# A change to a kernel

A Trainium2 kernel in raw Bass. Each change is traced through the code before it is run; then its result is given, and at the end why.

## The inputs

From the reference program:

~~~python
kernel_name = 'mk_adaln_attn_ffn_d1_seqx_r8_3b5f33'
~~~

The reference program's inputs, by name, type and shape:

~~~text
x: float32 [32, 128, 128]
cond_512: float32 [32, 64]
L0_cond_weight: float32 [128, 128]
L0_cond_bias: float32 [128]
L0_cond_affine_w: float32 [128, 64]
L0_cond_affine_b: float32 [128]
L0_attn_Wq: float32 [128, 1024]
L0_attn_Wk: float32 [128, 256]
L0_attn_Wv: float32 [128, 256]
L0_attn_Wpost: float32 [1024, 128]
L0_cond2_k_aff_w: float32 [128, 64]
L0_cond2_k_aff_b: float32 [128]
L0_cond2_k_w: float32 [128, 128]
L0_cond2_k_b: float32 [128]
L0_cond2_o_aff_w: float32 [128, 64]
L0_cond2_o_aff_b: float32 [128]
L0_cond2_o_w: float32 [128, 128]
L0_cond2_o_b: float32 [128]
L0_ffn_gate_w: float32 [8, 128]
L0_ffn_W1: float32 [8, 128, 128]
L0_ffn_b1: float32 [8, 128]
L0_ffn_W2: float32 [8, 128, 128]
L0_ffn_b2: float32 [8, 128]
~~~

## The kernel

This version passes the check below. Parts that the changes do not touch are left out, as marked.

~~~python
from contextlib import ExitStack
import numpy as np
import concourse.bass as bass
from concourse import mybir
F32 = mybir.dt.float32
BF16 = mybir.dt.bfloat16
I32 = mybir.dt.int32
ALU = mybir.AluOpType
ACT = mybir.ActivationFunctionType
AX = mybir.AxisListType
P = 128
BATCH = 32
TOKENS = BATCH * P
COND = 64
GROUPS, HPG, KEY = 4, 4, 64
HEADS = GROUPS * HPG
CHUNKS = HEADS * KEY // P
MH, MD = 16, 8
SHIFTS = MH // 2 + 1
EXPERTS = 8
CAP = int(1.25 * TOKENS / EXPERTS)
QUAD = 4
QUADS = BATCH // QUAD
CLAMP = 256.0
EPS = 1e-8
KEY_SCALE = 1.0 / KEY ** 0.5
MIX_SCALE = 1.0 / MD ** 0.5
EARLY, RECENT = range(BATCH - QUAD), range(BATCH - QUAD, BATCH)
LOOP_FROM, LOOP_TO = 4, BATCH - 2
def build(nc, xT, condT, aff_wT, aff_b, mod_wT, mod_b, wq, wk, wv, wpost, gate_wT,
          w1, b1T, w2, b2, out):
    ctx = ExitStack()
    with ctx:
        def sb(name, shape, dt=F32):
            return ctx.enter_context(nc.sbuf_tensor(name, shape, dt))
        def pb(name, shape, dt=F32):
            return ctx.enter_context(nc.psum_tensor(name, shape, dt))
        def sem(name):
            return ctx.enter_context(nc.semaphore(name))
        x_all = sb("x_all", [P, TOKENS])
        tok_all = sb("tok_all", [P, TOKENS])
        acc_all = sb("acc_all", [P, BATCH, P])
        logits = sb("logits", [P, BATCH, EXPERTS])
        ident = sb("ident", [P, P])
# ... lines 45 to 55 left out
        gate_sb = sb("gate_sb", [P, EXPERTS])
# ... lines 57 to 60 left out
        style = sb("style", [P, 3, BATCH])
        demod = sb("demod", [P, 3, BATCH])
# ... lines 63 to 76 left out
        row_max = sb("row_max", [P, P])
        neg_max = sb("neg_max", [P, P], BF16)
        prob = sb("prob", [P, 2, HPG, P])
        recip_den = sb("recip_den", [P, 2, HPG])
        att = sb("att", [P, HEADS, KEY])
        attT = sb("attT", [P, CHUNKS, P])
        x1T = sb("x1T", [P, P])
        x1s = sb("x1s", [P, P])
        kxT = sb("kxT", [P, P])
        kx2 = sb("kx2", [P, 2, 2 * P])
        pair = sb("pair", [P, SHIFTS, P])
        score = sb("score", [P, MH, 2 * MH])
        h_max = sb("h_max", [P, MH])
# ... lines 90 to 92 left out
        h_rden = sb("h_rden", [P, MH])
        mix_lo = sb("mix_lo", [P, MH // 2, P])
        mix_hi = sb("mix_hi", [P, MH // 2, P])
        mix_sum = sb("mix_sum", [P, P])
        mix = sb("mix", [P, P])
        mixT = sb("mixT", [P, P])
        tokT = sb("tokT", [P, P])
        r_max = sb("r_max", [P, BATCH])
        r_key = sb("r_key", [P, BATCH])
        gates = sb("gates", [P, BATCH, EXPERTS])
        rest = sb("rest", [P, BATCH, EXPERTS])
        cand = sb("cand", [P, BATCH, EXPERTS])
        first = sb("first", [P, BATCH, EXPERTS])
# ... lines 106 to 121 left out
        w2_run = sb("w2_run", [P, EXPERTS, P])
        gate_run = sb("gate_run", [P, EXPERTS, BATCH])
        bank_s = pb("bank_s", [P, HPG, P])
        bank_t = [pb(f"bank_t{i}", [P, HPG, P]) for i in range(2)]
        bank_a = [pb(f"bank_a{i}", [P, 512]) for i in range(2)]
        misc = [pb(f"misc{i}", [P, QUAD, P]) for i in range(3)]
        bank_e = [bank_s, misc[2]]
        bank_b = [b[:, :].rearrange("p (t f) -> p t f", f=P) for b in bank_a] + [misc[0][:, :, :], misc[1][:, :, :]]
        def att_bank(g):
            return bank_a[g % 2][:, 0:HPG * (KEY + 1)].rearrange("p (w e) -> p w e", e=KEY + 1)
        s_ld_mod, s_ld_modw, s_ld_x0, s_ld_x, s_ld_qkv = (sem("ld_mod"), sem("ld_modw"), sem("ld_x0"),
                                                         sem("ld_x"), sem("ld_qkv"))
        s_ld_post, s_ld_ffn = sem("ld_post"), sem("ld_ffn")
        s_out = sem("out_written")
        s_const, s_blank, s_zero = sem("const"), sem("blank"), sem("zero")
# ... lines 137 to 141 left out
        s_s_mm, s_max, s_t_mm, s_prob = sem("s_mm"), sem("max"), sem("t_mm"), sem("prob")
        s_av_mm, s_rden, s_att = sem("av_mm"), sem("rden"), sem("att")
        s_neg_mm, s_neg = sem("neg_mm"), sem("neg")
        s_attT_mm, s_attT = sem("attT_mm"), sem("attT")
        s_post_mm, s_x1T, s_x1s, s_kx_mm, s_kxT = sem("post_mm"), sem("x1T"), sem("x1s"), sem("kx_mm"), sem("kxT")
        s_kxn_mm, s_kx2, s_x1n_mm, s_x1n = sem("kxn_mm"), sem("kx2"), sem("x1n_mm"), sem("x1n")
        s_pair, s_score, s_twice, s_mirror = sem("pair"), sem("score"), sem("twice"), sem("mirror")
        s_hmax, s_shifted, s_weight = sem("hmax"), sem("shifted"), sem("weight")
        s_hden, s_hrden, s_lo, s_hi = sem("hden"), sem("hrden"), sem("lo"), sem("hi")
        s_msum, s_mix, s_mixT_mm, s_mixT = sem("msum"), sem("mix"), sem("mixT_mm"), sem("mixT")
        s_o_mm, s_tok, s_tok_kept, s_log_mm, s_log = (sem("o_mm"), sem("tok"), sem("tok_kept"),
                                                      sem("log_mm"), sem("log"))
        s_rt, s_rt_exp, s_cnt_mm, s_gT_mm, s_gT = sem("rt"), sem("rt_exp"), sem("cnt_mm"), sem("gT_mm"), sem("gT")
        s_b2_mm, s_b2 = sem("b2_mm"), sem("b2")
        s_gate_now, s_w2_now, s_b1 = sem("gate_now"), sem("w2_now"), sem("b1")
        s_w1, s_h_mm, s_h, s_e_mm = sem("w1"), sem("h_mm"), sem("h"), sem("e_mm")
        s_e = sem("e")
        ROUTE_STEPS = {}
        def n(b):
            return b + 1
        def need(eng, s, v):
            if not (isinstance(v, int) and v <= 0):
                eng.wait_ge(s, v)
        def has(b):
            return not isinstance(b, int) or 0 <= b < BATCH
        def bank_users(bank, s):
            a, c, h, d = s + 1, s - 1, s - 2, s - 3
            return ((("q0", a, [(s_q, 2 * a + 1)]), ("q1", a, [(s_q, 2 * a + 2)]),
                     ("kv", a, [(s_v, n(a)), (s_k, 4 * n(a))]), ("y", a + 1, [(s_y_raw, n(a + 1))])),
                    (("att0", c, [(s_attT, 2 * c + 1)]), ("neg", s, [(s_neg, n(s))]), ("kx", c, [(s_kxT, n(c))]),
                     ("kxn", c, [(s_kx2, n(c))]), ("o", d, [(s_tok, n(d))])),
                    (("att1", c, [(s_attT, 2 * c + 2)]), ("post", c, [(s_x1T, n(c))]), ("mix", d, [(s_mixT, n(d))]),
                     ("x1n", c, [(s_x1n, n(c))]), ("log", d, [(s_log, n(d))])))[bank]
        def bank_free(eng, bank, s, use):
            now = bank_users(bank, s)
            at = [u[0] for u in now].index(use)
            for _, b, readers in (*reversed(now[:at]), *reversed(bank_users(bank, s - 1))):
                if has(b):
                    for sm, v in readers:
                        eng.wait_ge(sm, v)
                    return
        def slots(eng, slot):
            for s in range(-2, LOOP_FROM):
                slot(s, s % 2)
            with eng.Fori(LOOP_FROM // 2, LOOP_TO // 2) as two:
                slot(two * 2, 0)
                slot(two * 2 + 1, 1)
            for s in range(LOOP_TO, BATCH + 3):
                slot(s, s % 2)
        def late(s):
            return isinstance(s, int) and s > BATCH
        def col(b):
            return bass.ds(b * P, P)
        block = ctx.enter_context(nc.Block())
        @block.vector
        def _(dve):
            V = nc.vector
            V.memset(ones[:, :], 1.0).then_inc(s_zero, 1)
            V.memset(b2_rows[:, :, :], 0.0).then_inc(s_zero, 1)
            V.memset(k_pad[:, :, :, :, :], 0.0).then_inc(s_zero, 1)
            V.memset(v1[:, :, :, :], 1.0).then_inc(s_zero, 1)
            V.memset(row_max[:, :], 0.0).then_inc(s_zero, 1)
            dve.wait_ge(s_ld_modw, 16)
            V.tensor_tensor(modw_sq[:, :, :], modw_sb[:, :, :], modw_sb[:, :, :], ALU.mult).then_inc(s_sq, 1)
            dve.wait_ge(s_style, 3)
            V.tensor_tensor(style_sq[:, :, :], style[:, :, :], style[:, :, :], ALU.mult).then_inc(s_sq, 1)
            dve.wait_ge(s_power_mm, 1)
            V.tensor_scalar(power[:, :, :], misc[1][:, 0, 0:3 * BATCH].rearrange("p (m b) -> p m b", m=3),
                            EPS, None, ALU.add).then_inc(s_power, 1)
            dve.wait_ge(s_root, 1)
            V.reciprocal(inv_root[:, :, :], root[:, :, :]).then_inc(s_demod, 1)
# ... lines 213 to 221 left out
            def group_max(s, g):
                dve.wait_ge(s_s_mm, 4 * s + g + 1)
                need(dve, s_neg_mm, n(s - 1))
                V.tensor_reduce(row_max[:, HPG * g:HPG * (g + 1)], bank_s[:, :, :], AX.X,
                                ALU.max).then_inc(s_max, 1)
            def invert(s, g):
                dve.wait_ge(s_av_mm, 4 * s + g + 1)
                need(dve, s_att, 4 * s + g - 1)
                V.reciprocal(recip_den[:, g % 2, :].unsqueeze(2), att_bank(g)[:, :, KEY:KEY + 1]).then_inc(s_rden, 1)
            def normalise(s, g):
                need(dve, s_attT_mm, 2 * n(s - 1))
                dve.wait_ge(s_rden, 4 * s + g + 1)
                V.tensor_tensor(att[:, HPG * g:HPG * (g + 1), :], att_bank(g)[:, :, 0:KEY],
                                recip_den[:, g % 2, :].unsqueeze(2).to_broadcast([P, HPG, KEY]),
                                ALU.mult).then_inc(s_att, 1)
            steps = [0]
            def step(ins):
                steps[0] += 1
                ins.then_inc(s_rt, 1)
                dve.wait_ge(s_rt, steps[0])
                return steps[0]
            def over_e(t):
                return t.unsqueeze(2).to_broadcast([P, t.shape[1], EXPERTS])
            def over_t(t, tiles=range(BATCH)):
                return t[:, :].unsqueeze(1).to_broadcast([P, len(tiles), EXPERTS])
            def part(t, tiles):
                return t[:, tiles[0]:tiles[-1] + 1]
            def first_choice(tiles):
                lg, rs, cd, fi = (part(t, tiles) for t in (logits, rest, cand, first))
                top, key_ = part(r_max, tiles), part(r_key, tiles)
                step(V.tensor_reduce(top, lg, AX.X, ALU.max))
                ROUTE_STEPS["exp", tiles[0]] = step(V.tensor_tensor(rs, lg, over_e(top), ALU.subtract))
                step(V.scalar_tensor_tensor(out=cd, in0=rs, scalar=0.0, in1=over_t(rank8, tiles),
                                            op0=ALU.is_equal, op1=ALU.mult))
                step(V.tensor_reduce(key_, cd, AX.X, ALU.max))
                step(V.tensor_tensor(fi, over_t(rank8, tiles), over_e(key_), ALU.is_equal))
            def second_choice(tiles, exps):
                rs, cd, fi, ch, gt = (part(t, tiles) for t in (rest, cand, first, chosen, gates))
                top, key_ = part(r_max, tiles), part(r_key, tiles)
                dve.wait_ge(s_rt_exp, exps)
                step(V.scalar_tensor_tensor(out=rs, in0=fi, scalar=-2.0, in1=gt, op0=ALU.mult, op1=ALU.add))
                step(V.tensor_reduce(top, rs, AX.X, ALU.max))
                step(V.tensor_tensor(cd, rs, over_e(top), ALU.is_equal))
                step(V.tensor_tensor(cd, cd, over_t(rank8, tiles), ALU.mult))
                step(V.tensor_reduce(key_, cd, AX.X, ALU.max))
                step(V.tensor_tensor(ch, over_t(rank8, tiles), over_e(key_), ALU.is_equal))
                step(V.tensor_tensor(ch, ch, fi, ALU.add))
            def slot(s, j):
                a, c, h, d = s + 1, s - 1, s - 2, s - 3
                A, B, C, H, D = has(a), has(s), has(c), has(h), has(d)
# ... lines 272 to 274 left out
                if A:
                    dve.wait_ge(s_yT, n(a))
                    V.tensor_tensor(x_all[:, col(a)], x_all[:, col(a)], yT[:, :], ALU.add).then_inc(s_xy, 1)
                if D:
                    dve.wait_ge(s_weight, n(d))
# ... lines 280 to 284 left out
                if D:
                    V.tensor_reduce(h_den[:, :], weight[:, jd, :, :].rearrange("p r h -> p h r"), AX.X,
                                    ALU.add).then_inc(s_hden, 1)
                    dve.wait_ge(s_lo, 4 * d + 1)
                    V.tensor_tensor(mix_lo[:, 0:4, :], mix_lo[:, 0:4, :], mix_lo[:, 4:8, :], ALU.add).then_inc(s_lo, 1)
                if C:
                    dve.wait_ge(s_post_mm, n(c))
                    dve.wait_ge(s_xy, n(c))
                    need(dve, s_x1n_mm, n(c - 1))
                    need(dve, s_x1s, n(c - 1))
                    V.tensor_tensor(x1T[:, :], misc[2][:, 0, :], x_all[:, col(c)], ALU.add).then_inc(s_x1T, 1)
                if D:
                    dve.wait_ge(s_hden, n(d))
                    V.reciprocal(h_rden[:, :], h_den[:, :]).then_inc(s_hrden, 1)
                    dve.wait_ge(s_lo, 4 * d + 2)
                    V.tensor_tensor(mix_lo[:, 0:2, :], mix_lo[:, 0:2, :], mix_lo[:, 2:4, :], ALU.add).then_inc(s_lo, 1)
                    dve.wait_ge(s_lo, 4 * d + 3)
                    V.tensor_tensor(mix_lo[:, 0, :], mix_lo[:, 0, :], mix_lo[:, 1, :], ALU.add).then_inc(s_lo, 1)
                def mixed():
                    if D:
                        dve.wait_ge(s_lo, 4 * d + 4)
                        dve.wait_ge(s_hi, 4 * d + 4)
                        V.tensor_tensor(mix_sum[:, :], mix_lo[:, 0, :], mix_hi[:, 0, :], ALU.add).then_inc(s_msum, 1)
                        dve.wait_ge(s_hrden, n(d))
                        dve.wait_ge(s_msum, n(d))
                        need(dve, s_mixT_mm, n(d - 1))
                        V.tensor_tensor(mix[:, :].rearrange("p (h e) -> p h e", e=MD),
                                        mix_sum[:, :].rearrange("p (h e) -> p h e", e=MD),
                                        h_rden[:, :].unsqueeze(2).to_broadcast([P, MH, MD]), ALU.mult).then_inc(s_mix, 1)
                def head_scores():
                    if H:
                        dve.wait_ge(s_pair, n(h))
                        need(dve, s_shifted, n(h - 1))
                        V.tensor_reduce(score[:, 0:SHIFTS, 0:MH], pair[:, :, :].rearrange("p r (h e) -> p r h e", e=MD),
                                        AX.X, ALU.add).then_inc(s_score, 1)
                    if H:
                        dve.wait_ge(s_score, n(h))
                        V.tensor_copy(score[:, 1:MH // 2, MH:2 * MH], score[:, 1:MH // 2, 0:MH]).then_inc(s_twice, 1)
                    if H:
                        dve.wait_ge(s_twice, n(h))
                        top = MH // 2 - 1
                        V.tensor_copy(score[:, SHIFTS:MH, 0:MH],
                                      bass.AP(score, top * (2 * MH - 1) + MH,
                                              [[2 * MH * MH, P], [-(2 * MH - 1), top], [1, MH]])).then_inc(s_mirror, 1)
                    if H:
                        dve.wait_ge(s_mirror, n(h))
                        V.tensor_reduce(h_max[:, :], score[:, :, 0:MH].rearrange("p r h -> p h r"), AX.X,
                                        ALU.max).then_inc(s_hmax, 1)
                    if H:
                        dve.wait_ge(s_hmax, n(h))
                        need(dve, s_weight, n(h - 1))
                        V.tensor_tensor(shifted[:, :, :], score[:, :, 0:MH],
                                        h_max[:, :].unsqueeze(1).to_broadcast([P, MH, MH]),
                                        ALU.subtract).then_inc(s_shifted, 1)
                if late(s):
                    head_scores()
                    mixed()
                    if s == BATCH + 1:
                        dve.wait_ge(s_log, len(EARLY))
                        dve.wait_ge(s_const, 3)
                        first_choice(EARLY)
                    else:
                        second_choice(EARLY, 1)
                else:
                    mixed()
# ... lines 350 to 376 left out
                    V.tensor_scalar(yT[:, :], y_raw[:, :], CLAMP, -CLAMP, ALU.min, ALU.max).then_inc(s_yT, 1)
                if B:
                    invert(s, 3)
                if B:
                    normalise(s, 3)
            slots(dve, slot)
            dve.wait_ge(s_log, BATCH)
            first_choice(RECENT)
            second_choice(RECENT, 2)
            ROUTE_STEPS["count"] = step(V.tensor_reduce(count[:, :], chosen[:, :, :].rearrange("p t e -> p e t"),
                                                        AX.X, ALU.add))
            step(V.tensor_reduce(r_key[:, :], gates[:, :, :], AX.X, ALU.add))
            step(V.reciprocal(r_max[:, :], r_key[:, :]))
# ... lines 390 to 404 left out
            ROUTE_STEPS["order"] = step(V.tensor_copy(order[:, :], order_f[:, :]))
            step(V.tensor_reduce(kept[:, :], keep[:, :], AX.X, ALU.add))
            step(V.tensor_scalar(n_run[:, 0:1], kept[:, :], 2.0, None, ALU.max))
            ROUTE_STEPS["n"] = step(V.tensor_scalar(n_run[:, 1:2], kept[:, :], -1.0, 1.0, ALU.add, ALU.max))
            V.memset(r_key[:, :], 0.0).then_inc(s_e, 2 * QUAD)
            runs = dve.value_load(n_run[0:1, 0:1], min_val=2, max_val=EXPERTS - 1)
            for q in range(QUADS):
                dve.wait_ge(s_b2_mm, q + 1)
                t = acc_all[:, q * QUAD:(q + 1) * QUAD, :]
                V.tensor_tensor(t, t, bank_b[q % len(bank_b)], ALU.add).then_inc(s_b2, 1)
            dve.wait_ge(s_b2, QUADS)
            with dve.Fori(0, runs) as k:
                with dve.Fori(0, QUADS // 2) as two:
                    q = two * 2
                    for i in range(2):
                        dve.wait_ge(s_gate_now, k + 1)
                        dve.wait_ge(s_e_mm, k * QUADS + q + i + 1)
                        for t in range(QUAD):
                            tile = (q + i) * QUAD + t
                            row = acc_all[:, bass.ds(tile, 1), :].rearrange("p a f -> p (a f)")
                            gate = gate_run[:, :, :].rearrange("p k t -> p (k t)")[:, bass.ds(k * BATCH + tile, 1)]
                            V.scalar_tensor_tensor(out=row, in0=bank_e[i][:, t, :], scalar=gate, in1=row,
                                                   op0=ALU.mult, op1=ALU.add).then_inc(s_e, 1)
        @block.sync
        def _(sp):
# ... lines 430 to 456 left out
        def _(pe):
# ... lines 458 to 471 left out
            def scores(s, j, g):
                need(pe, s_max, 4 * s + g)
                for i in range(2):
                    last = mm(bank_s[:, 2 * i:2 * i + 2, :], q16[:, j, 2 * g + i, :],
                              k16[:, j, g, :, :], start=(i == 0), stop=True, skip_group_check=True)
                last.then_inc(s_s_mm, 1)
            def scores_t(s, j, g):
                need(pe, s_prob, 4 * s + g - 1)
                for par in range(2):
                    mm(bank_t[g % 2][:, par:HPG:2, :], k_pad[:, j, g, par, :],
                       qT[:, j, 2 * g:2 * g + 2, :], start=(par == 0), stop=False, skip_group_check=True)
                for w in range(HPG):
                    last = mm(bank_t[g % 2][:, w, :], pick[:, HPG * g + w, :], neg_max[:, :],
                              start=False, stop=True, skip_group_check=True)
                last.then_inc(s_t_mm, 1)
            def attend(s, j, g):
                pe.wait_ge(s_prob, 4 * s + g + 1)
                need(pe, s_att, 4 * s + g - 1)
                for w in range(HPG):
                    last = mm(att_bank(g)[:, w, :], prob[:, g % 2, w, :], v1[:, j, g, :],
                              start=(w == 0), stop=True, skip_group_check=True)
                last.then_inc(s_av_mm, 1)
            def queries(b, half):
                for c in range(4 * half, 4 * half + 4):
                    last = mm(misc[0][:, c % 4, :], wq_sb[:, c * P:(c + 1) * P], yT[:, :],
                              start=(c % 4 == 0), stop=True, skip_group_check=True)
                last.then_inc(s_q_mm, 1)
            def att_transpose(b, half):
                pe.wait_ge(s_att, 4 * b + 2 * half + 2)
                for c in range(4 * half, 4 * half + 4):
                    last = nc.tensor.transpose(misc[1 + half][:, c % 4, :],
                                               att[:, 2 * c:2 * c + 2, :].rearrange("p h e -> p (h e)"),
                                               ident[:, :])
                last.then_inc(s_attT_mm, 1)
            def slot(s, j):
                a, c, h, d = s + 1, s - 1, s - 2, s - 3
                A, B, C, H, D = has(a), has(s), has(c), has(h), has(d)
                ja = 1 - j
                if C:
                    bank_free(pe, 1, s, "att0")
                    att_transpose(c, 0)
                if B:
                    scores(s, j, 3)
                if C:
                    bank_free(pe, 2, s, "att1")
# ... lines 517 to 520 left out
                if B:
                    bank_free(pe, 1, s, "neg")
                    pe.wait_ge(s_max, 4 * s + 4)
                    nc.tensor.transpose(misc[1][:, 0, :], row_max[:, :], ident[:, :]).then_inc(s_neg_mm, 1)
                if C:
                    if isinstance(s, int) and c == 0:
                        pe.wait_ge(s_ld_post, 32)
                    pe.wait_ge(s_attT, 2 * n(c))
                    for k in range(CHUNKS):
                        last = mm(misc[2][:, 0, :], wpost_sb[:, k, :], attT[:, k, :],
                                  start=(k == 0), stop=(k == CHUNKS - 1))
                    last.then_inc(s_post_mm, 1)
                if B:
                    pe.wait_ge(s_neg, n(s))
                    scores_t(s, j, 0)
                if A:
                    bank_free(pe, 0, s, "q1")
                    queries(a, 1)
                if C:
                    bank_free(pe, 1, s, "kx")
                    pe.wait_ge(s_x1s, n(c))
                    mm(misc[1][:, 0, :], modw_sb[:, 1, :], x1s[:, :], start=True, stop=True).then_inc(s_kx_mm, 1)
                if B:
                    scores_t(s, j, 1)
                if C:
                    pe.wait_ge(s_kxT, n(c))
                    nc.tensor.transpose(misc[1][:, 0, :], kxT[:, :], ident[:, :]).then_inc(s_kxn_mm, 1)
                if D:
                    bank_free(pe, 2, s, "mix")
                    pe.wait_ge(s_mix, n(d))
                    nc.tensor.transpose(misc[2][:, 0, :], mix[:, :], ident[:, :]).then_inc(s_mixT_mm, 1)
                if A:
                    bank_free(pe, 0, s, "kv")
                    for i in range(2):
                        mm(misc[0][:, i, :], wk_sb[:, i * P:(i + 1) * P], yT[:, :],
                           start=(i == 0), stop=True, skip_group_check=True)
                    mm(misc[0][:, 2:4, :].rearrange("p a f -> p (a f)"), yT[:, :], wv_sb[:, :], start=False,
                       stop=True, skip_group_check=True).then_inc(s_kv_mm, 1)
                if B:
                    attend(s, j, 0)
                if C:
                    bank_free(pe, 2, s, "x1n")
                    nc.tensor.transpose(misc[2][:, 0, :], x1T[:, :], ident[:, :]).then_inc(s_x1n_mm, 1)
                if D:
                    bank_free(pe, 1, s, "o")
                    pe.wait_ge(s_mixT, n(d))
                    mm(misc[1][:, 0, :], modw_sb[:, 2, :], mixT[:, :], start=True, stop=True).then_inc(s_o_mm, 1)
                if B:
                    scores_t(s, j, 2)
                if B:
                    attend(s, j, 1)
                if A:
                    pe.wait_ge(s_q16, n(a))
                    pe.wait_ge(s_k16, n(a))
                    scores(a, ja, 0)
                if B:
                    scores_t(s, j, 3)
                if A:
                    scores(a, ja, 1)
                if B:
                    attend(s, j, 2)
                if A:
                    scores(a, ja, 2)
                if has(a + 1):
                    bank_free(pe, 0, s, "y")
                    pe.wait_ge(s_xs, n(a + 1))
                    mm(misc[0][:, 0, :], modw_sb[:, 0, :], xs[:, j, :], start=True, stop=True).then_inc(s_y_mm, 1)
                if B:
                    attend(s, j, 3)
                if D:
                    bank_free(pe, 2, s, "log")
                    pe.wait_ge(s_tok, n(d))
                    mm(misc[2][:, 0, 0:EXPERTS], tokT[:, :], gate_sb[:, :], start=True, stop=True).then_inc(s_log_mm, 1)
            slots(pe, slot)
            pe.wait_ge(s_log, BATCH)
            pe.wait_ge(s_rt, ROUTE_STEPS["count"])
            mm(misc[0][:, 0, 0:EXPERTS], ones[:, :], count[:, :], start=True, stop=True).then_inc(s_cnt_mm, 1)
            pe.wait_ge(s_rt, ROUTE_STEPS["gates"])
            for i in range(2):
                src = gates[:, i * 16:(i + 1) * 16, :].rearrange("p t e -> p (t e)")
                last = nc.tensor.transpose(misc[1][:, i, :], src, ident[:, :])
            last.then_inc(s_gT_mm, 1)
            pe.wait_ge(s_gT, 1)
            pe.wait_ge(s_ld_ffn, 16 * (3 + P // EXPERTS))
            for q in range(QUADS):
                need(pe, s_b2, q - len(bank_b) + 1)
                i = q * QUAD
                mm(bank_b[q % len(bank_b)], gatesT[:, i // 16, :],
                   b2_rows[:, i % 16:i % 16 + QUAD, :],
                   start=True, stop=True).then_inc(s_b2_mm, 1)
            def hidden(q, i):
                mm(bank_t[i][:, :, :], w1_now[:, :], tok_all[:, bass.ds(q * QUAD * P, QUAD * P)],
                   start=True, stop=True).then_inc(s_h_mm, 1)
            def output(k, q, i):
                pe.wait_ge(s_w2_now, k + 1)
                pe.wait_ge(s_h, k * QUADS + q + 1)
                pe.wait_ge(s_e, (k * QUADS + q + 1) * QUAD)
                for t in range(QUAD):
                    last = mm(bank_e[i][:, t, :], hT[:, i, t * P:(t + 1) * P],
                              w2_run[:, bass.ds(k, 1), :].rearrange("p a f -> p (a f)"),
                              start=(t == 0), stop=True, skip_group_check=True)
                last.then_inc(s_e_mm, 1)
            pe.wait_ge(s_tok_kept, BATCH)
            pe.wait_ge(s_rt, ROUTE_STEPS["n"])
            runs = pe.value_load(n_run[0:1, 0:1], min_val=2, max_val=EXPERTS - 1)
            pe.wait_ge(s_w1, 1)
            hidden(0, 0)
            hidden(1, 1)
            with pe.Fori(0, runs) as k:
# ... lines 630 to 639 left out
        def _(act):
            def f(out_, in_, func=ACT.Copy, **kw):
                return nc.scalar.activation(out_, in_, func, **kw)
# ... lines 643 to 650 left out
            act.wait_ge(s_demod, 5)
            act.wait_ge(s_zero, 5)
            def exp_scores(s, g):
                act.wait_ge(s_t_mm, 4 * s + g + 1)
                need(act, s_av_mm, 4 * s + g - 1)
                f(prob[:, g % 2, :, :], bank_t[g % 2][:, :, :], ACT.Exp, scale=KEY_SCALE).then_inc(s_prob, 1)
            def copy_q(b, j, half):
                act.wait_ge(s_q_mm, 2 * b + half + 1)
                need(act, s_t_mm, 4 * n(b - 2))
                need(act, s_q16, n(b - 2))
                f(qT[:, j, 4 * half:4 * half + 4, :], misc[0][:, :, :]).then_inc(s_q, 1)
            def copy_att(b, half):
                need(act, s_post_mm, n(b - 1))
                act.wait_ge(s_attT_mm, 2 * b + half + 1)
                f(attT[:, 4 * half:4 * half + 4, :], misc[1 + half][:, :, :]).then_inc(s_attT, 1)
            def route_exp(tiles):
                act.wait_ge(s_rt, ROUTE_STEPS["exp", tiles[0]])
                f(gates[:, tiles[0]:tiles[-1] + 1, :], rest[:, tiles[0]:tiles[-1] + 1, :], ACT.Exp).then_inc(s_rt_exp, 1)
            def slot(s, j):
                a, c, h, d = s + 1, s - 1, s - 2, s - 3
                A, B, C, H, D = has(a), has(s), has(c), has(h), has(d)
                ja, jc, jh, jd = 1 - j, 1 - j, j, 1 - j
                def head_weights():
                    if H:
                        act.wait_ge(s_shifted, n(h))
                        need(act, s_mix, n(h - 2))
                        need(act, s_hi, 4 * n(h - 2))
                        f(weight[:, jh, :, :], shifted[:, :, :], ACT.Exp, scale=MIX_SCALE).then_inc(s_weight, 1)
                if isinstance(s, int) and s == BATCH + 2:
                    route_exp(EARLY)
                if late(s):
                    head_weights()
                if C:
                    copy_att(c, 0)
                    copy_att(c, 1)
                if A:
                    copy_q(a, ja, 0)
                if B:
                    act.wait_ge(s_neg_mm, n(s))
                    need(act, s_t_mm, 4 * n(s - 1))
                    f(neg_max[:, :], misc[1][:, 0, :], scale=-1.0).then_inc(s_neg, 1)
                if C:
                    act.wait_ge(s_x1T, n(c))
                    need(act, s_kx_mm, n(c - 1))
                    act.wait_ge(s_demod, 5)
                    f(x1s[:, :], x1T[:, :], scale=style[:, 1, bass.ds(c, 1)]).then_inc(s_x1s, 1)
                if B:
                    exp_scores(s, 0)
                if A:
                    copy_q(a, ja, 1)
                if C:
                    act.wait_ge(s_kx_mm, n(c))
# ... lines 703 to 733 left out
                if A:
                    need(act, s_av_mm, 4 * n(a - 2))
                    f(v1[:, ja, :, 0:KEY],
                      misc[0][:, 2:4, :].rearrange("p a (g e) -> p (a g) e", e=KEY)).then_inc(s_v, 1)
                if B:
                    exp_scores(s, 2)
                if C:
                    act.wait_ge(s_x1n_mm, n(c))
                    act.wait_ge(s_zero, 5)
                    f(acc_all[:, bass.ds(c, 1), :].rearrange("p a f -> p (a f)"),
                      misc[2][:, 0, :]).then_inc(s_x1n, 1)
                if D:
                    act.wait_ge(s_o_mm, n(d))
                    need(act, s_log_mm, n(d - 1))
                    need(act, s_tok_kept, n(d - 1))
                    act.wait_ge(s_demod, 5)
                    f(tokT[:, :], misc[1][:, 0, :], ACT.Identity, scale=demod[:, 2, bass.ds(d, 1)],
                      bias=modb_sb[:, 2:3]).then_inc(s_tok, 1)
                if B:
                    exp_scores(s, 3)
                if has(a + 1):
                    act.wait_ge(s_y_mm, n(a + 1))
                    need(act, s_yT, n(a))
                    act.wait_ge(s_demod, 5)
                    f(y_raw[:, :], misc[0][:, 0, :], ACT.Identity, scale=demod[:, 0, bass.ds(a + 1, 1)],
                      bias=modb_sb[:, 0:1]).then_inc(s_y_raw, 1)
                if D:
                    act.wait_ge(s_log_mm, n(d))
                    act.wait_ge(s_ld_mod, 64)
                    f(logits[:, bass.ds(d, 1), :].rearrange("p a e -> p (a e)"),
                      misc[2][:, 0, 0:EXPERTS]).then_inc(s_log, 1)
            slots(act, slot)
            route_exp(RECENT)
            act.wait_ge(s_gT_mm, 1)
            f(gatesT[:, :, :], misc[1][:, 0:2, :]).then_inc(s_gT, 1)
            def set_expert(k, e):
                f(gate_run[:, bass.ds(k, 1), :].rearrange("p a t -> p (a t)"),
                  gates[:, :, bass.ds(e, 1)].rearrange("p t a -> p (t a)")).then_inc(s_gate_now, 1)
                f(w2_run[:, bass.ds(k, 1), :], w2_sb[:, bass.ds(e, 1), :]).then_inc(s_w2_now, 1)
            def set_hidden(e):
                f(b1_now[:, :], b1_sb[:, bass.ds(e, 1)]).then_inc(s_b1, 1)
                f(w1_now[:, :], w1_sb[:, bass.ds(e, 1), :].rearrange("p a f -> p (a f)")).then_inc(s_w1, 1)
            def relu(count, i):
                act.wait_ge(s_h_mm, count)
                f(hT[:, i, :], bank_t[i][:, :, :].rearrange("p t f -> p (t f)"), ACT.Relu,
                  bias=b1_now[:, :]).then_inc(s_h, 1)
# ... lines 780 to 788 left out
            with act.Fori(0, runs) as k:
                e = act.value_load(order[0:1, bass.ds(k + 1, 1)], min_val=0, max_val=EXPERTS - 1)
                set_expert(k + 1, e)
                with act.Fori(0, QUADS // 2 - 1) as two:
                    for i in range(2):
                        relu(k * QUADS + two * 2 + (3 + i), i)
                act.wait_ge(s_h, k * QUADS + QUADS)
                act.wait_ge(s_demod, 5)
                set_hidden(e)
# ... lines 798 to 801 left out
        def _(pool):
            G = nc.gpsimd
            G.memset(ident[:, :], 0.0).then_inc(s_blank, 1)
            G.memset(pick[:, :, :], 0.0).then_inc(s_blank, 1)
            pool.wait_ge(s_blank, 2)
            G.affine_select(out=ident[:, :], in_=ident[:, :], compare_op=ALU.not_equal, fill=1.0, base=0,
                            pattern=[[-1, P]], channel_multiplier=1).then_inc(s_const, 1)
            G.affine_select(out=pick[:, :, :], in_=pick[:, :, :], compare_op=ALU.not_equal, fill=1.0, base=0,
                            pattern=[[-1, HEADS], [0, P]], channel_multiplier=1).then_inc(s_const, 1)
            pool.wait_ge(s_style, 3)
            def keep_tokens(b):
                pool.wait_ge(s_tok, n(b))
                pool.wait_ge(s_ld_x0, 16)
                G.tensor_copy(tok_all[:, col(b)], tokT[:, :]).then_inc(s_tok_kept, 1)
            def slot(s, j):
                a, c, h, d = s + 1, s - 1, s - 2, s - 3
                A, B, C, H, D = has(a), has(s), has(c), has(h), has(d)
                ja, jc, jh, jd = 1 - j, 1 - j, j, 1 - j
                def xs_of(b, jb):
                    need(pool, s_y_mm, n(b - 2))
                    pool.wait_ge(s_style, 3)
                    G.tensor_tensor(xs[:, jb, :], x_all[:, col(b)],
                                    style[:, 0, bass.ds(b, 1)].to_broadcast([P, P]), ALU.mult).then_inc(s_xs, 1)
                if D:
                    pool.wait_ge(s_weight, n(d))
                    need(pool, s_msum, n(d - 1))
                    G.tensor_tensor(mix_hi[:, :, :].rearrange("p r (h e) -> p r h e", e=MD),
                                    weight[:, jd, MH // 2:MH, :].unsqueeze(3).to_broadcast([P, MH // 2, MH, MD]),
                                    bass.AP(kx2, jd * 2 * P + MD * MH // 2,
                                            [[4 * P, P], [MD, MH // 2], [MD, MH], [1, MD]]),
                                    ALU.mult).then_inc(s_hi, 1)
                    for i, r in enumerate((4, 2, 1)):
                        pool.wait_ge(s_hi, 4 * d + i + 1)
                        G.tensor_tensor(mix_hi[:, 0:r, :], mix_hi[:, 0:r, :], mix_hi[:, r:2 * r, :],
                                        ALU.add).then_inc(s_hi, 1)
                if isinstance(s, int) and s == BATCH + 2:
                    keep_tokens(d - 1)
                if C:
                    pool.wait_ge(s_kx2, n(c))
                    need(pool, s_score, n(c - 1))
                    G.tensor_tensor(pair[:, :, :],
                                    bass.AP(kx2, jc * 2 * P, [[4 * P, P], [0, SHIFTS], [1, P]]),
                                    bass.AP(kx2, jc * 2 * P, [[4 * P, P], [MD, SHIFTS], [1, P]]),
                                    ALU.mult).then_inc(s_pair, 1)
                if isinstance(s, int) and s == -2:
                    pool.wait_ge(s_ld_x0, 16)
                if isinstance(s, int) and s + 2 == QUAD:
                    pool.wait_ge(s_ld_x, 32)
                if has(s + 2):
                    xs_of(s + 2, j)
                if D and not (isinstance(s, int) and s == BATCH + 1):
                    keep_tokens(d)
                if isinstance(s, int) and s == 0:
                    for e in range(EXPERTS):
                        G.memset(index8[:, e:e + 1], float(e))
                        last = G.memset(rank8[:, e:e + 1], float(EXPERTS - e))
                    last.then_inc(s_const, 1)
            slots(pool, slot)
_INS = ("xT", "condT", "aff_wT", "aff_b", "mod_wT", "mod_b", "wq", "wk", "wv", "wpost", "gate_wT",
        "w1", "b1T", "w2", "b2")
def kernel(x, cond_512, L0_cond_weight, L0_cond_bias, L0_cond_affine_w, L0_cond_affine_b, L0_attn_Wq,
# ... lines 863 to 880 left out
    ins = [nc.dram_tensor(f"in_{k}", arrays[k].shape, mybir.dt.from_np(arrays[k].dtype),
                          kind="ExternalInput").ap() for k in _INS]
    out = nc.dram_tensor("out", (TOKENS, P), F32, kind="ExternalOutput").ap()
# ... lines 884 to 887 left out
~~~

## The check

Each version is built for the chip and then run in the instruction-level simulator with its race detector on. The run must end, and the outputs must be finite and agree with the reference within bounds. A version can fail by a data race, a semaphore race, a deadlock, NaN or inf, wrong values, a read of memory that it has not written, or a refusal by the build. The simulator fills memory that was never written with NaN and refuses most reads of bytes that still belong to an earlier tile. The race detector takes semaphore waits and drains, with what follows from them, as order. Queue order serves between TensorE's matmuls and transposes, except in the row-tile case below; on another engine it does not order a compute instruction's write after an earlier compute instruction's read, whatever the distance. It also counts as data races, when nothing orders them, two engines on one PSUM bank and 32-partition quadrant, reads included; two matmuls from different row tiles of one tiling mode into one bank and quadrant; and two Pool instructions in which different Q7 cores both read or both write the same 16 partitions, the cores being counted from each operand's start partition. A wait on an engine's compute instruction covers its earlier compute instructions. Most reads of SBUF or PSUM bytes last written under another tensor's name are refused, padding included.

## Change 1, to the kernel above

~~~diff
--- before.py
+++ after.py
@@ -80,7 +80,6 @@
         recip_den = sb("recip_den", [P, 2, HPG])
         att = sb("att", [P, HEADS, KEY])
         attT = sb("attT", [P, CHUNKS, P])
-        x1T = sb("x1T", [P, P])
         x1s = sb("x1s", [P, P])
         kxT = sb("kxT", [P, P])
         kx2 = sb("kx2", [P, 2, 2 * P])
@@ -96,7 +95,6 @@
         mix_sum = sb("mix_sum", [P, P])
         mix = sb("mix", [P, P])
         mixT = sb("mixT", [P, P])
-        tokT = sb("tokT", [P, P])
         r_max = sb("r_max", [P, BATCH])
         r_key = sb("r_key", [P, BATCH])
         gates = sb("gates", [P, BATCH, EXPERTS])
@@ -125,8 +123,9 @@
         bank_t = [pb(f"bank_t{i}", [P, HPG, P]) for i in range(2)]
         bank_a = [pb(f"bank_a{i}", [P, 512]) for i in range(2)]
         misc = [pb(f"misc{i}", [P, QUAD, P]) for i in range(3)]
+        bank_x = [b[:, :, :] for b in bank_t] + [b[:, :].rearrange("p (t f) -> p t f", f=P) for b in bank_a]
         bank_e = [bank_s, misc[2]]
-        bank_b = [b[:, :].rearrange("p (t f) -> p t f", f=P) for b in bank_a] + [misc[0][:, :, :], misc[1][:, :, :]]
+        bank_b = bank_x[2:] + [misc[0][:, :, :], misc[1][:, :, :]]
         def att_bank(g):
             return bank_a[g % 2][:, 0:HPG * (KEY + 1)].rearrange("p (w e) -> p w e", e=KEY + 1)
         s_ld_mod, s_ld_modw, s_ld_x0, s_ld_x, s_ld_qkv = (sem("ld_mod"), sem("ld_modw"), sem("ld_x0"),
@@ -149,7 +148,7 @@
         s_hmax, s_shifted, s_weight = sem("hmax"), sem("shifted"), sem("weight")
         s_hden, s_hrden, s_lo, s_hi = sem("hden"), sem("hrden"), sem("lo"), sem("hi")
         s_msum, s_mix, s_mixT_mm, s_mixT = sem("msum"), sem("mix"), sem("mixT_mm"), sem("mixT")
-        s_o_mm, s_tok, s_tok_kept, s_log_mm, s_log = (sem("o_mm"), sem("tok"), sem("tok_kept"),
+        s_o_mm, s_tok, s_log_mm, s_log = (sem("o_mm"), sem("tok"),
                                                       sem("log_mm"), sem("log"))
         s_rt, s_rt_exp, s_cnt_mm, s_gT_mm, s_gT = sem("rt"), sem("rt_exp"), sem("cnt_mm"), sem("gT_mm"), sem("gT")
         s_b2_mm, s_b2 = sem("b2_mm"), sem("b2")
@@ -170,8 +169,7 @@
                      ("kv", a, [(s_v, n(a)), (s_k, 4 * n(a))]), ("y", a + 1, [(s_y_raw, n(a + 1))])),
                     (("att0", c, [(s_attT, 2 * c + 1)]), ("neg", s, [(s_neg, n(s))]), ("kx", c, [(s_kxT, n(c))]),
                      ("kxn", c, [(s_kx2, n(c))]), ("o", d, [(s_tok, n(d))])),
-                    (("att1", c, [(s_attT, 2 * c + 2)]), ("post", c, [(s_x1T, n(c))]), ("mix", d, [(s_mixT, n(d))]),
-                     ("x1n", c, [(s_x1n, n(c))]), ("log", d, [(s_log, n(d))])))[bank]
+                    (("att1", c, [(s_attT, 2 * c + 2)]), ("post", c, [(s_x1T, n(c))]), ("mix", d, [(s_mixT, n(d))])))[bank]
         def bank_free(eng, bank, s, use):
             now = bank_users(bank, s)
             at = [u[0] for u in now].index(use)
@@ -188,6 +186,8 @@
                 slot(two * 2 + 1, 1)
             for s in range(LOOP_TO, BATCH + 3):
                 slot(s, s % 2)
+        def s_is(s, number):
+            return isinstance(s, int) and s == number
         def late(s):
             return isinstance(s, int) and s > BATCH
         def col(b):
@@ -290,9 +290,7 @@
                 if C:
                     dve.wait_ge(s_post_mm, n(c))
                     dve.wait_ge(s_xy, n(c))
-                    need(dve, s_x1n_mm, n(c - 1))
-                    need(dve, s_x1s, n(c - 1))
-                    V.tensor_tensor(x1T[:, :], misc[2][:, 0, :], x_all[:, col(c)], ALU.add).then_inc(s_x1T, 1)
+                    V.tensor_tensor(x_all[:, col(c)], misc[2][:, 0, :], x_all[:, col(c)], ALU.add).then_inc(s_x1T, 1)
                 if D:
                     dve.wait_ge(s_hden, n(d))
                     V.reciprocal(h_rden[:, :], h_den[:, :]).then_inc(s_hrden, 1)
@@ -340,7 +338,7 @@
                     head_scores()
                     mixed()
                     if s == BATCH + 1:
-                        dve.wait_ge(s_log, len(EARLY))
+                        dve.wait_ge(s_log, 1)
                         dve.wait_ge(s_const, 3)
                         first_choice(EARLY)
                     else:
@@ -380,7 +378,7 @@
                 if B:
                     normalise(s, 3)
             slots(dve, slot)
-            dve.wait_ge(s_log, BATCH)
+            dve.wait_ge(s_log, 2)
             first_choice(RECENT)
             second_choice(RECENT, 2)
             ROUTE_STEPS["count"] = step(V.tensor_reduce(count[:, :], chosen[:, :, :].rearrange("p t e -> p e t"),
@@ -408,6 +406,7 @@
             ROUTE_STEPS["n"] = step(V.tensor_scalar(n_run[:, 1:2], kept[:, :], -1.0, 1.0, ALU.add, ALU.max))
             V.memset(r_key[:, :], 0.0).then_inc(s_e, 2 * QUAD)
             runs = dve.value_load(n_run[0:1, 0:1], min_val=2, max_val=EXPERTS - 1)
+            dve.wait_ge(s_x1n, QUADS)
             for q in range(QUADS):
                 dve.wait_ge(s_b2_mm, q + 1)
                 t = acc_all[:, q * QUAD:(q + 1) * QUAD, :]
@@ -503,6 +502,20 @@
                                                att[:, 2 * c:2 * c + 2, :].rearrange("p h e -> p (h e)"),
                                                ident[:, :])
                 last.then_inc(s_attT_mm, 1)
+            half_early = len(EARLY) // 2
+            def gate_logits(tiles):
+                pe.wait_ge(s_tok, tiles[-1] + 1)
+                for b in tiles:
+                    last = mm(bank_s[:, :, :].rearrange("p w f -> p (w f)")[:, b * EXPERTS:(b + 1) * EXPERTS],
+                              tok_all[:, col(b)], gate_sb[:, :], start=(b == 0), stop=True, skip_group_check=True)
+                last.then_inc(s_log_mm, 1)
+            def x1_transpose(quads):
+                pe.wait_ge(s_x1T, BATCH)
+                for q in quads:
+                    need(pe, s_x1n, q - 3)
+                    for t in range(QUAD):
+                        last = nc.tensor.transpose(bank_x[q % 4][:, t, :], x_all[:, col(q * QUAD + t)], ident[:, :])
+                    last.then_inc(s_x1n_mm, 1)
             def slot(s, j):
                 a, c, h, d = s + 1, s - 1, s - 2, s - 3
                 A, B, C, H, D = has(a), has(s), has(c), has(h), has(d)
@@ -530,6 +543,8 @@
                         last = mm(misc[2][:, 0, :], wpost_sb[:, k, :], attT[:, k, :],
                                   start=(k == 0), stop=(k == CHUNKS - 1))
                     last.then_inc(s_post_mm, 1)
+                if s_is(s, BATCH):
+                    gate_logits(EARLY[half_early:])
                 if B:
                     pe.wait_ge(s_neg, n(s))
                     scores_t(s, j, 0)
@@ -558,9 +573,6 @@
                        stop=True, skip_group_check=True).then_inc(s_kv_mm, 1)
                 if B:
                     attend(s, j, 0)
-                if C:
-                    bank_free(pe, 2, s, "x1n")
-                    nc.tensor.transpose(misc[2][:, 0, :], x1T[:, :], ident[:, :]).then_inc(s_x1n_mm, 1)
                 if D:
                     bank_free(pe, 1, s, "o")
                     pe.wait_ge(s_mixT, n(d))
@@ -575,6 +587,9 @@
                     scores(a, ja, 0)
                 if B:
                     scores_t(s, j, 3)
+                if s_is(s, BATCH - 1):
+                    pe.wait_ge(s_max, 4 * BATCH)
+                    gate_logits(EARLY[:half_early])
                 if A:
                     scores(a, ja, 1)
                 if B:
@@ -587,12 +602,14 @@
                     mm(misc[0][:, 0, :], modw_sb[:, 0, :], xs[:, j, :], start=True, stop=True).then_inc(s_y_mm, 1)
                 if B:
                     attend(s, j, 3)
-                if D:
-                    bank_free(pe, 2, s, "log")
-                    pe.wait_ge(s_tok, n(d))
-                    mm(misc[2][:, 0, 0:EXPERTS], tokT[:, :], gate_sb[:, :], start=True, stop=True).then_inc(s_log_mm, 1)
+                if s_is(s, BATCH):
+                    x1_transpose(range(QUADS // 2))
+                if s_is(s, BATCH + 1):
+                    x1_transpose(range(QUADS // 2, QUADS))
+                if s_is(s, BATCH + 2):
+                    gate_logits(RECENT)
             slots(pe, slot)
-            pe.wait_ge(s_log, BATCH)
+            pe.wait_ge(s_log, 2)
             pe.wait_ge(s_rt, ROUTE_STEPS["count"])
             mm(misc[0][:, 0, 0:EXPERTS], ones[:, :], count[:, :], start=True, stop=True).then_inc(s_cnt_mm, 1)
             pe.wait_ge(s_rt, ROUTE_STEPS["gates"])
@@ -601,6 +618,7 @@
                 last = nc.tensor.transpose(misc[1][:, i, :], src, ident[:, :])
             last.then_inc(s_gT_mm, 1)
             pe.wait_ge(s_gT, 1)
+            pe.wait_ge(s_x1n, QUADS)
             pe.wait_ge(s_ld_ffn, 16 * (3 + P // EXPERTS))
             for q in range(QUADS):
                 need(pe, s_b2, q - len(bank_b) + 1)
@@ -620,7 +638,7 @@
                               w2_run[:, bass.ds(k, 1), :].rearrange("p a f -> p (a f)"),
                               start=(t == 0), stop=True, skip_group_check=True)
                 last.then_inc(s_e_mm, 1)
-            pe.wait_ge(s_tok_kept, BATCH)
+            pe.wait_ge(s_tok, BATCH)
             pe.wait_ge(s_rt, ROUTE_STEPS["n"])
             runs = pe.value_load(n_run[0:1, 0:1], min_val=2, max_val=EXPERTS - 1)
             pe.wait_ge(s_w1, 1)
@@ -666,6 +684,15 @@
             def route_exp(tiles):
                 act.wait_ge(s_rt, ROUTE_STEPS["exp", tiles[0]])
                 f(gates[:, tiles[0]:tiles[-1] + 1, :], rest[:, tiles[0]:tiles[-1] + 1, :], ACT.Exp).then_inc(s_rt_exp, 1)
+            def copy_logits(tiles, products):
+                act.wait_ge(s_log_mm, products)
+                cols = slice(tiles[0] * EXPERTS, (tiles[-1] + 1) * EXPERTS)
+                f(logits[:, tiles[0]:tiles[-1] + 1, :].rearrange("p t e -> p (t e)"),
+                  bank_s[:, :, :].rearrange("p w f -> p (w f)")[:, cols]).then_inc(s_log, 1)
+            def copy_x1(quads):
+                for q in quads:
+                    act.wait_ge(s_x1n_mm, q + 1)
+                    f(acc_all[:, q * QUAD:(q + 1) * QUAD, :], bank_x[q % 4]).then_inc(s_x1n, 1)
             def slot(s, j):
                 a, c, h, d = s + 1, s - 1, s - 2, s - 3
                 A, B, C, H, D = has(a), has(s), has(c), has(h), has(d)
@@ -676,10 +703,12 @@
                         need(act, s_mix, n(h - 2))
                         need(act, s_hi, 4 * n(h - 2))
                         f(weight[:, jh, :, :], shifted[:, :, :], ACT.Exp, scale=MIX_SCALE).then_inc(s_weight, 1)
-                if isinstance(s, int) and s == BATCH + 2:
+                if s_is(s, BATCH + 2):
                     route_exp(EARLY)
                 if late(s):
                     head_weights()
+                if s_is(s, BATCH + 1):
+                    copy_x1(range(QUADS // 2, QUADS))
                 if C:
                     copy_att(c, 0)
                     copy_att(c, 1)
@@ -693,7 +722,7 @@
                     act.wait_ge(s_x1T, n(c))
                     need(act, s_kx_mm, n(c - 1))
                     act.wait_ge(s_demod, 5)
-                    f(x1s[:, :], x1T[:, :], scale=style[:, 1, bass.ds(c, 1)]).then_inc(s_x1s, 1)
+                    f(x1s[:, :], x_all[:, col(c)], scale=style[:, 1, bass.ds(c, 1)]).then_inc(s_x1s, 1)
                 if B:
                     exp_scores(s, 0)
                 if A:
@@ -737,17 +766,10 @@
                       misc[0][:, 2:4, :].rearrange("p a (g e) -> p (a g) e", e=KEY)).then_inc(s_v, 1)
                 if B:
                     exp_scores(s, 2)
-                if C:
-                    act.wait_ge(s_x1n_mm, n(c))
-                    act.wait_ge(s_zero, 5)
-                    f(acc_all[:, bass.ds(c, 1), :].rearrange("p a f -> p (a f)"),
-                      misc[2][:, 0, :]).then_inc(s_x1n, 1)
                 if D:
                     act.wait_ge(s_o_mm, n(d))
-                    need(act, s_log_mm, n(d - 1))
-                    need(act, s_tok_kept, n(d - 1))
                     act.wait_ge(s_demod, 5)
-                    f(tokT[:, :], misc[1][:, 0, :], ACT.Identity, scale=demod[:, 2, bass.ds(d, 1)],
+                    f(tok_all[:, col(d)], misc[1][:, 0, :], ACT.Identity, scale=demod[:, 2, bass.ds(d, 1)],
                       bias=modb_sb[:, 2:3]).then_inc(s_tok, 1)
                 if B:
                     exp_scores(s, 3)
@@ -757,11 +779,11 @@
                     act.wait_ge(s_demod, 5)
                     f(y_raw[:, :], misc[0][:, 0, :], ACT.Identity, scale=demod[:, 0, bass.ds(a + 1, 1)],
                       bias=modb_sb[:, 0:1]).then_inc(s_y_raw, 1)
-                if D:
-                    act.wait_ge(s_log_mm, n(d))
-                    act.wait_ge(s_ld_mod, 64)
-                    f(logits[:, bass.ds(d, 1), :].rearrange("p a e -> p (a e)"),
-                      misc[2][:, 0, 0:EXPERTS]).then_inc(s_log, 1)
+                if s_is(s, BATCH):
+                    copy_logits(EARLY, 2)
+                    copy_x1(range(QUADS // 2))
+                if s_is(s, BATCH + 2):
+                    copy_logits(RECENT, 3)
             slots(act, slot)
             route_exp(RECENT)
             act.wait_ge(s_gT_mm, 1)
@@ -809,10 +831,6 @@
             G.affine_select(out=pick[:, :, :], in_=pick[:, :, :], compare_op=ALU.not_equal, fill=1.0, base=0,
                             pattern=[[-1, HEADS], [0, P]], channel_multiplier=1).then_inc(s_const, 1)
             pool.wait_ge(s_style, 3)
-            def keep_tokens(b):
-                pool.wait_ge(s_tok, n(b))
-                pool.wait_ge(s_ld_x0, 16)
-                G.tensor_copy(tok_all[:, col(b)], tokT[:, :]).then_inc(s_tok_kept, 1)
             def slot(s, j):
                 a, c, h, d = s + 1, s - 1, s - 2, s - 3
                 A, B, C, H, D = has(a), has(s), has(c), has(h), has(d)
@@ -834,8 +852,6 @@
                         pool.wait_ge(s_hi, 4 * d + i + 1)
                         G.tensor_tensor(mix_hi[:, 0:r, :], mix_hi[:, 0:r, :], mix_hi[:, r:2 * r, :],
                                         ALU.add).then_inc(s_hi, 1)
-                if isinstance(s, int) and s == BATCH + 2:
-                    keep_tokens(d - 1)
                 if C:
                     pool.wait_ge(s_kx2, n(c))
                     need(pool, s_score, n(c - 1))
@@ -849,8 +865,6 @@
                     pool.wait_ge(s_ld_x, 32)
                 if has(s + 2):
                     xs_of(s + 2, j)
-                if D and not (isinstance(s, int) and s == BATCH + 1):
-                    keep_tokens(d)
                 if isinstance(s, int) and s == 0:
                     for e in range(EXPERTS):
                         G.memset(index8[:, e:e + 1], float(e))
~~~

### Trace

1. The hunks, in order.
 - Buffers `x1T` and `tokT` go.
 - `bank_x` = bank_t0, bank_t1, bank_a0, bank_a1; `bank_b` is rebuilt from it with the same banks.
 - Semaphore `s_tok_kept` goes.
 - `bank_users` for misc[2] loses "x1n" and "log".
 - `s_is` is added.
 - Vector: x1 is written in place into `x_all[:, col(c)]`; `s_log` waits become 1 and 2; a wait `s_x1n` >= 8 precedes the b2 adds.
 - TensorE: `gate_logits` writes bank_s at slots 31, 32 and 34; `x1_transpose` fills bank_x at the ends of slots 32 and 33; the per-slot transposes and logit products go; waits change to `s_log` 2, `s_x1n` 8 and `s_tok` 32.
 - ScalarE: `copy_logits` and `copy_x1` are added; tokens go straight into `tok_all`; the per-slot `acc_all` and `logits` copies go.
 - Pool: `keep_tokens` goes.

2. In-place x1. Can `V.tensor_tensor(x_all[:, col(c)], misc[2][:, 0, :], x_all[:, col(c)], ...)` overwrite x before Pool has read it? `xs_of(c)` runs at slot c-2 and increments `s_xs`. TensorE waits for `s_xs` before the y product. ScalarE waits for `s_y_mm` before `y_raw`, and Vector's clamp follows from that through the y semaphores. The in-place `x_all` addition waits `s_yT` n(a), and the new write waits `s_xy` n(c). The chain closes it. `x1s` reads the same column after `s_x1T` n(c). The dropped `s_x1s` and `s_x1n_mm` waits protected a single shared buffer; each tile now has its own column. The operands are one PSUM and one SBUF input, which is legal.

3. misc[2] order. With att1, post, mix left, att1 of slot 10 looks back to slot 9's mix, tile 6, and waits `s_mixT` 7. That mix had itself waited for `s_x1T` of post in slot 9. For early slots where D is false the search falls to post. Removed users leave no hole.

4. bank_s at slot 31. `pe.wait_ge(s_max, 4 * BATCH)` is 128, so Vector's last `group_max` read is over, and a = 32 issues no more scores. The first product has start at b == 0, which on the Trainium skill's PSUM page clears the written-bits of the whole 2 KiB bank on the quadrants written. Later products have start False and disjoint 8-column ranges, so they overwrite: columns 0-111, 112-223, then 224-255. `s_tok` 14 and 28 are given in slots 16 and 30, before the waits at 31 and 32.

5. bank_s reads. `copy_logits(EARLY, 2)` stands near the end of ScalarE's slot 32, after `s_log_mm` 2. The write of 224-255 waits `s_tok` 32, which ScalarE gives in slot 34. A wait on that covers the earlier copy, so there is no bank conflict. `copy_logits(RECENT, 3)` waits `s_log_mm` 3. Expert output into bank_s follows `pe.wait_ge(s_log, 2)`. Closed.

6. tok_all. ScalarE writes `tok_all[:, col(d)]`, one column block per tile; TensorE reads after `s_tok`, finally 32 before `hidden`. The removed `s_log_mm` and `s_tok_kept` waits served the shared `tokT`. The removed `act.wait_ge(s_ld_mod, 64)` stood after the first logit product, so it could not have ordered that product's read of `gate_sb`. TensorE's own early waits are left out; nothing printed ties this to the change.

7. bank_x at slot 32, quads 0-3. bank_t: `attend(31, 3)` waited `s_prob` 128, so ScalarE's reads are done. bank_a: `att_transpose(31, 1)` waited `s_att` 128, so Vector's reads are done. `s_x1T` 32 comes from Vector's slot 32. ScalarE copies the four at the end of its slot 32 with `s_x1n_mm` 1 to 4, giving `s_x1n` 4. The output `acc_all[:, 0:4, :]` and the bank view are both [128, 4, 128].

8. Slot 33, quads 4-7. TensorE needs `s_x1n` 1 to 4, all given at ScalarE's slot 32. The question is where each side stands in slot 33. TensorE's order is: mix transpose of tile 30 (`s_mix` 31), then
 `pe.wait_ge(s_mixT, n(d))`
 with value 31, the o product, then `x1_transpose(range(4, 8))` at the end. ScalarE's order is: `head_weights()` for tile 31, then
 `copy_x1(range(QUADS // 2, QUADS))`
 whose first wait is `s_x1n_mm` 5, and only then the rest of the slot.

9. So ScalarE stops before everything else in slot 33 until TensorE has passed `s_mixT` 31. Who gives `s_mixT` 31? It copies misc[2] (PSUM) to `mixT`. Pool cannot touch PSUM, as the Trainium skill's PSUM page states, and the printed Pool slot has no such copy. TensorE cannot read PSUM. That leaves ScalarE or Vector, in either case in lines left out: 703-733 or 350-376. The write itself is not printed.

10. What the printed lines say about it. The `v1` copy carries no `s_kv_mm` wait, so that wait plausibly stands just before it in 703-733, where ScalarE's per-tile copies sit. The printed copies for attT, neg and o are ScalarE's, and its `tok` step directly consumes the o product. Vector's missing 27 lines must already hold three groups of maxima, three inverts, three normalisations and the non-late `head_scores` call. This is a leaning towards ScalarE, not proof.

11. Consequence if ScalarE owns the copy: its `mixT` copy of tile 30 lies after `copy_x1` in slot 33. ScalarE waits `s_x1n_mm` 5 with value 4. TensorE waits `s_mixT` 31 with value 30, before quad 4's transposes. Neither can advance: ScalarE's queue is strict FIFO on the Trainium skill's pages, and TensorE's transposes stay in program order. If Vector owns it, `mixed()` and `first_choice(EARLY)` (wait `s_log` 1, given in slot 32) come first, the copy follows, and the cycle does not exist.

12. Does `head_weights` in slot 33 block on its own? It waits `s_shifted` 32, from Vector's `head_scores`, which precedes `mixed()`; `s_mix` 30 and `s_hi` 120 are older. It clears. Slot 34's `route_exp(EARLY)` needs Vector's slot 33 only.

13. Tail. b2 products use bank_a and misc after `pe.wait_ge(s_x1n, QUADS)`; the b2 adds wait `s_x1n` 8 before touching `acc_all`; `hidden` reuses bank_t after the same wait. The removal of two [128, 128] buffers frees space.

14. Weighing. Memory order closes everywhere: steps 2 to 7 and 13. The one place with a cross-wait is slot 33, where the copy stands at the top of ScalarE's slot and the transposes at the end of TensorE's, behind `s_mixT` 31. With the writer unprinted but pointing to ScalarE, a deadlock there is the likeliest failure; a pass needs the `mixT` copy on Vector. The forecast is a hang in slot 33, with moderate confidence.

Verdict before the run: it deadlocks (chance of passing: 40 in 100).

### Result

The version deadlocked.

~~~text
DeadlockException: Deadlock detected!
simulate(): machine quiescent with 20 timeline(s) still parked — deadlock:
  core 0 I-1100: parked on SemWait { wait: SyncWait { sync_type: semaphore, id: 169, ant_name: Some("rt"), wait_mode: sem_ge_imm, wait_value: Some(41), wait_reg: None }, receive_overhead_ns: 0 }
  core 0 I-2230: parked on SemWait { wait: SyncWait { sync_type: semaphore, id: 164, ant_name: Some("mixT"), wait_mode: sem_ge_imm, wait_value: Some(31), wait_reg: None }, receive_overhead_ns: 29 }
  core 0 I-3073: parked on SemWait { wait: SyncWait { sync_type: semaphore, id: 148, ant_name: Some("x1n_mm"), wait_mode: sem_ge_imm, wait_value: Some(5), wait_reg: None }, receive_overhead_ns: 8 }
  core 0 I-3452: parked on SemWait { wait: SyncWait { sync_type: semaphore, id: 96, ant_name: Some("barrier_Pool_Activation_PE_DVE_SP_gather"), wait_mode: sem_ge_imm, wait_value: Some(4), wait_reg: None }, receive_overhead_ns: 8 }
  core 0 I-806: parked on SemWait { wait: SyncWait { sync_type: semaphore, id: 170, ant_name: Some("rt_exp"), wait_mode: sem_ge_imm, wait_value: Some(1), wait_reg: None }, receive_overhead_ns: 7 }
[cut]
~~~

## Trying a fix

Step 11 found it: ScalarE parks on `x1n_mm` 5 and TensorE on `mixT` 31. Vector's park on `rt_exp` 1, in `second_choice(EARLY, 1)` of slot 34, clears Vector as `mixT` writer. The second `copy_x1` must follow ScalarE's tile-30 work; the end of slot 33 supplies that.

~~~diff
--- before.py
+++ after.py
@@ -708,6 +708,4 @@
                 if late(s):
                     head_weights()
-                if s_is(s, BATCH + 1):
-                    copy_x1(range(QUADS // 2, QUADS))
                 if C:
                     copy_att(c, 0)
@@ -783,4 +781,6 @@
                     copy_logits(EARLY, 2)
                     copy_x1(range(QUADS // 2))
+                if s_is(s, BATCH + 1):
+                    copy_x1(range(QUADS // 2, QUADS))
                 if s_is(s, BATCH + 2):
                     copy_logits(RECENT, 3)
~~~

ScalarE can now give `s_mixT` 31 and `s_tok` 31 before it waits for `s_x1n_mm` 5 to 8. TensorE then reaches quads 4 to 7, whose waits for `s_x1n` 1 to 4 were met in slot 32. Counts, banks and space stay the same, and slot 34 needs nothing held back. The remaining risk is a race or an unmet load wait in left-out lines that the deadlock hid; the memory order recounted from printed lines looks closed. Chance of passing: 88 in 100.

The patched version passed the check.

The run confirms that the new place breaks the cycle and that no second fault was hidden; the patched version was not run on a chip. It cures the fault and gives up only the early copy of quads 4 to 7. The cause's "must follow ScalarE's tile-30 work" is too strong: `x1_transpose(range(QUADS // 2, QUADS))` at the head of TensorE's slot 33, ahead of the `mixT` wait, would also break the cycle.

## Why change 1 failed

The deciding rule is in the code: each engine's program meets its waits in order, and here neither increment can come first. The Trainium skill's PSUM page also calls ScalarE's queue strict FIFO and has matmuls complete in program order. Before the change, ScalarE's x1 copy stood after `exp_scores(s, 2)`, likely past the left-out `mixT` copy. A chip would hang too by that rule; not run.

The trace in hindsight. The forecast was right. Steps 8, 9 and 11 decided it. Steps 9 to 11 rested on left-out lines, taking ScalarE as the likely writer of `mixT`. The result settles that doubt as far as it matters: the increment comes after ScalarE's parked wait, and step 11's alternative, in which a Vector copy goes ahead without a cycle, did not occur. Step 12's claim that `head_weights` clears fits ScalarE having got as far as its `copy_x1` wait.

To carry over. When a change adds a producer on one engine and its copy on another, compare their places: check that no wait ahead of the producer needs, directly or through other engines, an increment that the copying engine issues after its wait for the producer.
